# A change to a kernel

A Trainium2 kernel in raw Bass. Each change is traced through the code before it is run; then its result is given, and at the end why.

## The inputs

From the reference program:

~~~python
kernel_name = 'mk_adaln_ffn_d2_seqx_r4_6dad5e'
~~~

The reference program's inputs, by name, type and shape:

~~~text
x: float32 [8, 256, 1024]
itok_B_0_7: int32 [8]
itok_B_0_23: int32 [8]
L0_cond_W: float32 [1024, 1024]
L0_cond_Wr: float32 [8, 1024]
L0_cond_A: float32 [8, 16, 1024]
L0_cond_B: float32 [8, 1024, 16]
L0_ffn_route_w: float32 [8, 1024]
L0_ffn_A: float32 [8, 16, 1024]
L0_ffn_Bw: float32 [8, 1024, 16]
L1_cond_W: float32 [1024, 1024]
L1_cond_b: float32 [1024]
L1_cond_lora_As: float32 [32, 1024, 16]
L1_cond_lora_Bs: float32 [32, 16, 1024]
L1_ffn_W_base: float32 [1024, 1024]
L1_ffn_b_base: float32 [1024]
L1_ffn_W_router: float32 [8, 1024]
L1_ffn_A: float32 [8, 16, 1024]
L1_ffn_B: float32 [8, 1024, 16]
~~~

## The kernel

This version passes the check below. Parts that the changes do not touch are left out, as marked.

~~~python
from contextlib import ExitStack
import concourse.bass as bass
from concourse import mybir
P = 128
F32 = mybir.dt.float32
F32R = mybir.dt.float32r
U32 = mybir.dt.uint32
I32 = mybir.dt.int32
ALU = mybir.AluOpType
ACT = mybir.ActivationFunctionType
NB, TPB, K, E, R, D = 8, 2, 8, 8, 16, 1024
ER = E * R
RC = E + ER
MC = RC + D
ZC = R + RC
DW = 256
SW = (R + MC - DW) // 2
KH = K // 2
Y_OF = [(0, DW - ZC), (DW - ZC, SW), (DW - ZC + SW, SW)]
CHUNKS = [(0, DW - R), (DW - R, SW), (DW - R + SW, SW)]
def adaln_ffn(nc, xT, lang_ids, slot_ids, W0, R0, A0, B0, Bw, W1, b1, lora_As, lora_Bs, F0, F1, F2, b_base, B1, out):
    C0C = ER + E + RC
    LANG_BIAS = 5.0
# ... lines 24 to 27 left out
    with ctx:
        def sb(name, shape, dt=F32, where=None):
            return (where or ctx).enter_context(nc.sbuf_tensor(name, shape, dt))
        def twin(name, shape, where=None):
            with ExitStack() as landing:
                raw = sb(f"{name}_raw", shape, where=landing)
            return sb(name, shape, F32R, where), raw
        def sem(name):
# ... lines 36 to 41 stand in the diff
        D0lo = sb("D0lo", [P, RC], F32R)
        Ebuf = sb("Ebuf", [96, RC], F32R)
        asraw = sb("asraw", [P, K, R])
        ws_hi, ws = [sb("ws_hi0", [P, D], F32R)], [twin("ws_lo0", [P, D])]
# ... lines 46 to 48 left out
        ws_lo = [t for t, _ in ws]
        ybuf = [sb(f"ybuf{i}", [P, D]) for i in range(2)]
        x_raw0 = sb("x_raw0", [P, 2 * D])
        ident = sb("ident", [P, P])
        iota = sb("iota", [P, E])
        ids = sb("ids", [1, 2 * NB], I32)
        lang = sb("lang", [P, NB], I32)
        langf = sb("langf", [P, NB])
        bias = sb("bias", [P, NB * E])
# ... lines 58 to 60 left out
        hg, wh, wz = sb("hg", [P, ER]), sb("wh", [P, ER]), sb("wz", [P, ER])
# ... lines 62 to 65 left out
        def gate_tiles(n):
            return dict(lg=sb(f"lg{n}", [P, E]), mx=sb(f"mx{n}", [P, 8]), ix=sb(f"ix{n}", [P, 8], U32),
                        ixf=sb(f"ixf{n}", [P, 2]), ex=sb(f"ex{n}", [P, 1]), den=sb(f"den{n}", [P, 1]),
# ... lines 69 to 86 stand in the diff
            with ExitStack() as raw:
                G_raw.append(sb(f"G_raw{p}", [P, 7, 2, SW], where=raw))
            G.append(sb(f"G{p}", [P, 7, 2, SW], F32R))
        right_factors(0)
        Mdir = sb("Mdir", [P, 2, K, DW], F32R)
# ... lines 92 to 101 stand in the diff
                Wb_of[c] = [sb(f"WbThi{c}", [P, K, CHUNKS[c][1]], F32R, second),
                            *twin(f"WbTlo{c}", [P, K, CHUNKS[c][1]], second)]
        B1Thi, (B1Tlo, B1raw) = ws_hi[0], ws[0]
# ... lines 105 to 113 left out
        banks = ctx.enter_context(nc.psum_tensor("banks", [P, 8, 512], F32))
        p0, pt = banks[:, 3, :], banks[:, 4, :]
# ... lines 116 to 118 left out
        pt_h1, pt_hg, pt_wz, pt_wh = (pt[:, P * i:P * (i + 1)] for i in range(4))
        ident_ready = sem("ident_ready")
        gp_step = sem("gp_step")
# ... lines 122 to 138 stand in the diff
        acc_step = sem("acc_step")
        bias_done, brow_hi, brow_lo = sem("bias_done"), sem("brow_hi"), sem("brow_lo")
        w1_hi, w1_lo = sem("w1_hi"), sem("w1_lo")
        m_done, m_hi, m_lo = sem("m_done"), sem("m_hi"), sem("m_lo")
        g_hi, g_lo, m_kept = sem("g_hi"), sem("g_lo"), sem("m_kept")
# ... lines 144 to 148 left out
        xT_hi, xT_lo = sem("xT_hi"), sem("xT_lo")
# ... lines 150 to 156 left out
        z0_done, wh_ready, twh_done = sem("z0_done"), sem("wh_ready"), sem("twh_done")
        whT_hi, whT_lo = sem("whT_hi"), sem("whT_lo")
        x1w_done, x1_sum = sem("x1w_done"), sem("x1_sum")
        m_ident, x2_in = sem("m_ident"), [sem(f"x2_in{i}") for i in range(2)]
# ... lines 161 to 169 left out
        def rows(t, k):
            return t[:, k * P:(k + 1) * P]
# ... lines 172 to 178 left out
        def split_of(hi, lo, k):
            return rows(hi, k), rows(lo, k)
        M_BANKS = [0, 5]
        M_ROWS = [p + par * KH for p in range(KH) for par in range(2)]
        LAST = K - 2
        def m_psum(par, c):
            n = CHUNKS[c][1]
# ... lines 186 to 191 stand in the diff
            return G[p][:, which, 0, :], G[p][:, which, 1, :]
        def right_raw(p, which):
            return G_raw[p][:, which, 1, :]
        def direct(which, row):
            return Mdir[:, which, row, R:DW]
        def m_lo_at(s, step):
            return 7 * (s // 2) + 3 * (s % 2) + step if s < 4 else 11 + s
        def m_hi_at(s, step):
            return 3 * s + step if s < 4 else 9 + s
        BIAS_PARTS = [(0, 400, 0), (400, 400, 5), (800, MC - 800, 0)]
# ... lines 202 to 219 stand in the diff
            return raw[:, i * D + j * KH * P:i * D + (j + 1) * KH * P]
        def left_of(turn):
            return dict(A11=LX[turn], A21=LY[turn], A12=LZ, A22=LV,
                        S1=LY[1 - turn], S2=LX[1 - turn], S3=LY[turn], S4=LX[turn])
        A_ORDER = [("A11", 0, 0, 2), ("A21", 1, 0, 4), ("A12", 0, 1, 5), ("A22", 1, 1, 3)]
# ... lines 225 to 231 left out
            if not isinstance(n, int) or n > 0:
                eng.wait_ge(s, n)
        @block.sync
# ... lines 235 to 284 stand in the diff
                for p, src in blocks:
                    sp.dma_start(Ebuf[p:p + R, :].bitcast(F32), src[bass.ds(b * R, R), 0:RC]).then_inc(e_in, 16)
            def load_fb(b):
                for p, src in blocks:
                    sp.dma_start(Fbuf[p:p + R, :].bitcast(F32), src[bass.ds(b * R, R), RC:MC]).then_inc(f_in, 16)
            def load_as(b, guard):
                slot = sp.value_load(ids[0:1, bass.ds(NB + b, 1)], min_val=0, max_val=lora_As.shape[0] - 1)
# ... lines 292 to 294 left out
                    sp.wait_ge(as_lo, b)
                sp.dma_start(asraw[:, :, :], src).then_inc(as_in, 16)
            def load_x(b, half, raw):
# ... lines 298 to 305 stand in the diff
            sp.dma_start(fe_hi_dram[P:P + 1, :], b_acc[0:1, :]).then_inc(fe_stored, 16)
            sp.dma_start(fe_lo_dram[P:P + 1, :], b_acc[32:33, :]).then_inc(fe_stored, 16)
            sp.wait_ge(fe_stored, 64)
            sp.wait_ge(memsets_done, 2)
            load_e(0)
            for p, src in blocks[0:2]:
                sp.dma_start(Ebuf[p + R:p + R + 1, :].bitcast(F32), src[P:P + 1, 0:RC]).then_inc(e_in, 16)
            sp.wait_ge(m_done, m_count(LAST, 2))
# ... lines 314 to 316 left out
            for p, src in blocks[0:2]:
                sp.dma_start(Fbuf[p + R:p + R + 1, :].bitcast(F32), src[P:P + 1, RC:MC]).then_inc(f_in, 16)
# ... lines 319 to 363 left out
        def _(gp):
# ... lines 365 to 396 left out
            def slot(b, turn, has_a, has_n):
# ... lines 398 to 404 left out
                if has_n:
                    gp.wait_ge(wh_ready, a + 2)
# ... lines 407 to 413 left out
            slot(NB - 1, 1, False, False)
        @block.scalar
        def _(act):
# ... lines 417 to 453 stand in the diff
                act.wait_ge(landed, nth)
                for h in range(2):
                    act.activation(half_of(xs[0], h), raw_block(raw, half, h), ACT.Copy).then_inc(xT_hi, 1)
            def exp0(t):
                act.wait_ge(max0_ready, t + 1)
                act.activation(G0["ex"][:, :], G0["mx"][:, 0:1], ACT.Exp, bias=G0["mx"][:, 1:2], scale=-1.0)\
                   .then_inc(exp0_ready, 1)
# ... lines 461 to 464 left out
            def hgT_part(t):
                wait_earlier(act, z0_done, t)
                hi_half(thg_done, t + 1, hgThi[:, :], pt_hg, hgT_hi)
            def whT_part(t, half):
                wait_earlier(act, x1w_done, (t - half) * 2)
                hi_half(twh_done, t + 1, whThi[:, half * P:(half + 1) * P], pt_wh, whT_hi)
# ... lines 471 to 495 left out
            def y_c11(b):
# ... lines 497 to 499 left out
                act.activation(ybuf[0][:, y0:y0 + n], ca, ACT.Copy).then_inc(y_act, 1)
# ... lines 501 to 506 left out
            def as_part(b):
                act.wait_ge(as_in, b * 16 + 16)
                wait_earlier(act, h1_done, b * 2)
                act.activation(Mdir[:, 0, :, 0:R], asraw[:, :, :], ACT.Copy).then_inc(as_hi, 1)
            def keep_fe(c):
# ... lines 512 to 540 stand in the diff
                keep(direct(0, row), m_psum(par, 0), m_hi)
                if p == 2:
                    keep(m_raw[:, 2 * par, :], m_psum(par, 1), m_kept)
                    keep(m_raw[:, 2 * par + 1, :], m_psum(par, 2), m_kept)
                elif par == 0:
                    keep(right(p, B11)[0], m_psum(par, 1), m_hi)
                    keep(right_raw(p, T3), m_psum(par, 2), m_hi)
                    act.wait_ge(m_lo, m_lo_at(s, 3))
# ... lines 549 to 643 left out
        def _(dve):
            def lo(out_, src, hi, scale=1.0):
                return dve.scalar_tensor_tensor(out=out_, in0=src, scalar=scale, in1=hi.bitcast(F32),
                                                op0=ALU.mult, op1=ALU.subtract)
# ... lines 648 to 700 stand in the diff
            def spread(out_, h, g):
                return dve.tensor_tensor(out_.rearrange("p (e r) -> p e r", e=E), h.rearrange("p (e r) -> p e r", e=E),
                                         g[:, :].unsqueeze(2).broadcast_to([P, E, R]), ALU.mult)
            def gates0(t, b, meanwhile=None):
                dve.wait_ge(p0_done, t + 1)
                dve.tensor_tensor(G0["lg"][:, :], p0[:, ER:ER + E], bias[:, bass.ds(b * E, E)], ALU.add).then_inc(lg0_ready, 1)
                iota_there()
                dve.wait_ge(lg0_ready, t + 1)
                gates_from(G0, G0["lg"][:, :], t, g0_step, max0_ready, exp0_ready, meanwhile)
                wait_earlier(dve, thg_done, t)
                spread(hg[:, :], p0[:, 0:ER], G0["g"]).then_inc(hg_ready, 1)
# ... lines 712 to 765 left out
            def hgT_part(t):
                dve.wait_ge(hgT_hi, t + 1)
                lo(hgTlo[:, :], pt_hg, hgThi[:, :]).then_inc(hgT_lo, 1)
            def whT_part(t, half):
                dve.wait_ge(whT_hi, t + 1)
                s = slice(half * P, (half + 1) * P)
                lo(whTlo[:, s], pt_wh, whThi[:, s]).then_inc(whT_lo, 1)
# ... lines 773 to 775 left out
            def x1_add(q, g, raw, bank=x1w):
                dve.wait_ge(x1w_done, q * 4 + g + 1)
                dve.tensor_tensor(raw_quarter(raw, g), by_half(bank), raw_quarter(raw, g), ALU.add).then_inc(x1_sum, 1)
# ... lines 779 to 837 left out
            def hs_part(t, half):
# ... lines 839 to 843 left out
                lo(hs[:, 64:64 + R], zd[half][:, 0:R], hs[:, 0:R]).then_inc(hs_ready, 1)
            def as_part(b):
                dve.wait_ge(as_hi, b + 1)
                lo(Mdir[:, 1, :, 0:R], asraw[:, :, :], Mdir[:, 0, :, 0:R]).then_inc(as_lo, 1)
            def keep_fe(c):
# ... lines 849 to 879 stand in the diff
                        nth = 2 * k + n
                        dve.wait_ge(acc_step, 3 * nth + c - 1 if nth else 1)
                        dve.scalar_tensor_tensor(out=b_acc[:, c0:c0 + w], in0=Wb_of[c][n][:, k, :].bitcast(F32),
                                                 scalar=bcol[:, k:k + 1], in1=b_acc[:, c0:c0 + w],
                                                 op0=ALU.mult, op1=ALU.add).then_inc(acc_step, 1)
            def add_ident(s):
                par, row = s % 2, M_ROWS[s]
                parts = y_parts(row)
                dve.wait_ge(m_done, m_count(s, parts[-1][0]))
                for c, at, o0, n in parts:
                    diag = m_psum(par, c)[:, at:at + n]
                    ins = dve.tensor_tensor(diag, diag, ident[:, o0:o0 + n], ALU.add)
                ins.then_inc(m_ident, 1)
            def sub(out_, a, b, ready):
                return dve.tensor_tensor(out_, a, b, ALU.subtract).then_inc(ready, 1)
            def lo_right(p, which, src, ready=None):
                hi, low = right(p, which)
# ... lines 897 to 906 stand in the diff
                    dve.wait_ge(m_hi, m_hi_at(s, 2))
                    lo_right(p, B11, m_psum(par, 1), m_lo)
                    dve.wait_ge(m_hi, m_hi_at(s, 3))
                    sub(right_raw(p, T1), right_raw(p, T3), m_psum(par, 1), m_lo)
                elif p < 2:
                    dve.wait_ge(m_hi, m_hi_at(s, 3))
# ... lines 913 to 916 left out
                    dve.wait_ge(m_lo, m_lo_at(s, 3))
                    sub(right_raw(p, T4), m_psum(par, 1), right_raw(p, T2), m_lo)
# ... lines 919 to 926 stand in the diff
            as_part(0)
            for c, (c0, n, _) in enumerate(BIAS_PARTS):
# ... lines 929 to 1031 left out
        @block.tensor
        def _(pe):
            def three(out_, l, r, start, stop, **kw):
# ... lines 1035 to 1069 stand in the diff
                    ins = three(p0[:, 0:C0C], left(k), (C0hi[:, k, :], C0lo[:, k, :]),
                                k == 0, k == K - 1, skip_group_check=True)
                ins.then_inc(p0_done, 1)
            def turn_small(s, nth, dst, src, done):
                pe.wait_ge(s, nth)
                pe.transpose(dst, src, ident[:, :]).then_inc(done, 1)
            def add_lora0(t):
                pe.wait_ge(hgT_lo, t + 1)
                three(p0[:, ER + E:C0C], (hgThi[:, :], hgTlo[:, :]), (D0hi[:, :], D0lo[:, :]), False, True,
                      skip_group_check=True).then_inc(z0_done, 1)
            def ffn0(q, g, bank):
                for n in range(2):
# ... lines 1082 to 1150 stand in the diff
            m_chunk(0, 1)
            pe.wait_ge(acc_step, 1 + 6 * K)
            pe.wait_ge(gp_step, 3)
            pe.wait_ge(m_lo, m_lo_at(K - 1, 1))
            def bias_part(c):
                c0, n, _ = BIAS_PARTS[c]
                pe.matmul(bias_psum(c), ones[:, :], b_acc[:, c0:c0 + n], start=True, stop=True).then_inc(bias_done, 1)
# ... lines 1158 to 1169 left out
            def slot(b, turn, has_a, has_n, first=False):
                m, a, n, q = b * 2, b * 2 + 2, b * 2 + 4, b + 1
                left = left_of(turn)
                PRODUCTS = [("A11", B11, ca, True), ("S2", T2, cb, True), ("A22", T4, ce, True), ("S1", T1, cd, True),
# ... lines 1174 to 1322 left out
def kernel(**inputs):
# ... lines 1324 to 1331 left out
    def by_er(t):
        return t.transpose(0, 2, 1).reshape(ER, D)
    ffn1 = by_c(_np.concatenate([W_router, A1.reshape(ER, D), Wb]))
# ... lines 1335 to 1341 stand in the diff
        Bw=by_er(Bw),
        W1=W1.reshape(K, P, K, P).transpose(2, 1, 0, 3).reshape(K, P, D),
# ... lines 1344 to 1352 stand in the diff
    arrays, args = {}, []
    for name, t in laid.items():
        a = _np.ascontiguousarray(t)
        arrays[f"in_{name}_dram"] = a
        args.append(nc.dram_tensor(f"in_{name}_dram", a.shape, _mybir.dt.from_np(a.dtype), kind="ExternalInput").ap())
# ... lines 1358 to 1361 left out
~~~

## The check

Each version is built for the chip and then run in the instruction-level simulator with its race detector on. The run must end, and the outputs must be finite and agree with the reference within bounds. A version can fail by a data race, a semaphore race, a deadlock, NaN or inf, wrong values, a read of memory that it has not written, or a refusal by the build. The simulator fills memory that was never written with NaN and refuses most reads of bytes that still belong to an earlier tile.

## Change 1, to the kernel above

~~~diff
--- before.py
+++ after.py
@@ -36,6 +36,8 @@
             return ctx.enter_context(nc.semaphore(name))
         C0hi = sb("C0hi", [P, K, C0C], F32R)
         C0lo, C0raw = twin("C0lo", [P, K, C0C])
+        with ExitStack() as adapters:
+            b0hi, (b0lo, b0raw) = sb("b0hi", [P, D], F32R, adapters), twin("b0lo", [P, D], adapters)
         BwThi = sb("BwThi", [P, D], F32R)
         BwTlo, BwTraw = twin("BwTlo", [P, D])
         D0hi = sb("D0hi", [P, RC], F32R)
@@ -69,18 +71,6 @@
                         w=sb(f"w{n}", [P, 2]), ga=sb(f"ga{n}", [P, E]), gb=sb(f"gb{n}", [P, E]),
                         g=sb(f"g{n}", [P, E]))
         G0, G1, GT = gate_tiles("c"), gate_tiles("f"), gate_tiles("t")
-        with ExitStack() as first:
-            R0T, R0raw = twin("R0T", [P, K, 2 * RC], first)
-            R0Thi, R0Tlo, R0raw = R0T[:, :, 0:RC], R0T[:, :, RC:2 * RC], R0raw[:, :, RC:2 * RC]
-            b0hi, (b0lo, b0raw) = sb("b0hi", [P, D], F32R, first), twin("b0lo", [P, D], first)
-            w0s_hi, w0s = list(ws_hi), list(ws)
-            for i in range(2, K):
-                w0s_hi.append(sb(f"w0s_hi{i}", [P, D], F32R, first))
-                w0s.append(twin(f"w0s_lo{i}", [P, D], first))
-            w0s_lo, w0raw = [t for t, _ in w0s], [raw for _, raw in w0s]
-            hsum = [sb(f"c0_sum{i}", [P, 4 * RC], where=first) for i in range(2)]
-            bshi, (bslo, bsraw) = sb("bshi", [P, D], F32R, first), twin("bslo", [P, D], first)
-        xT_first = [w0s_hi[2:4], w0s_lo[2:4]]
         w1raw = x_raw1[:, D:2 * D]
         G, G_raw = [], []
         def right_factors(p):
@@ -92,10 +82,22 @@
         with ExitStack() as fe:
             fe_keep = [sb("fe_keep_hi", [P, MC], F32R, fe), sb("fe_keep_lo", [P, MC], F32R, fe)]
         with ExitStack() as fold:
-            b_acc, m_raw = sb("b_acc", [P, MC], where=fold), sb("m_raw", [P, 4, SW], where=fold)
+            b_acc = sb("b_acc", [P, MC], where=fold)
+            with ExitStack() as second_tile:
+                xT_second = [sb("xT_second_hi", [P, D], F32R, second_tile), sb("xT_second_lo", [P, D], F32R, second_tile)]
+            m_raw = sb("m_raw", [P, 4, SW], where=fold)
         slot_u = [sb(f"left{i}", [P, 2, KH * P], F32R) for i in range(3)]
         hsT = [sb(f"hsT{i}", [96, P], F32R) for i in range(2)]
+        with ExitStack() as first:
+            R0T, R0raw = twin("R0T", [P, K, 2 * RC], first)
+            R0Thi, R0Tlo, R0raw = R0T[:, :, 0:RC], R0T[:, :, RC:2 * RC], R0raw[:, :, RC:2 * RC]
+            bs_hi_t, (bs_lo_t, bs_place) = sb("bs_hi_t", [P, D], F32R, first), twin("bs_lo_t", [P, D], first)
+            with ExitStack() as landing:
+                bs_raw = sb("bs_raw", [P, D], where=landing)
+            w0s_hi, w0s = sb("w0s_hi", [P, D], F32R, first), twin("w0s_lo", [P, D], first)
         right_factors(1)
+        W0_RING = [(w0s_hi, *w0s), (ws_hi[0], *ws[0]), (ws_hi[1], *ws[1]), (bs_hi_t, bs_lo_t, bs_place)]
+        xT_first = [[w0s_hi, w0s[0]], xT_second]
         with ExitStack() as second:
             Wb_of = [None, None, None]
             for c in (1, 2, 0):
@@ -122,17 +124,17 @@
         memsets_done = sem("memsets_done")
         bias_step = sem("bias_step")
         ids_in, lang_in, bcol_in, bbase_in = sem("ids_in"), sem("lang_in"), sem("bcol_in"), sem("bbase_in")
-        r0_in, r0_hi, r0_lo = [sem(f"r0_in{i}") for i in range(2)], sem("r0_hi"), sem("r0_lo")
-        w0_half_in, w0_in = sem("w0_half_in"), [sem(f"w0_in{i}") for i in range(K)]
-        w0_hi, w0_lo, w0_used = sem("w0_hi"), sem("w0_lo"), sem("w0_used")
+        r0_in, r0_hi, r0_lo = sem("r0_in"), sem("r0_hi"), sem("r0_lo")
+        w0_in, w0_hi, w0_lo = [sem(f"w0_in{i}") for i in range(K)], sem("w0_hi"), sem("w0_lo")
+        wf_in, wf_hi, wf_lo = [sem(f"wf_in{i}") for i in range(5)], sem("wf_hi"), sem("wf_lo")
         b0_in, b0_hi, b0_lo = sem("b0_in"), sem("b0_hi"), sem("b0_lo")
         bs_in, bs_hi, bs_lo = sem("bs_in"), sem("bs_hi"), sem("bs_lo")
         a0_in, a0_hi, a0_lo = sem("a0_in"), sem("a0_hi"), sem("a0_lo")
         x0_in = [sem(f"x0_in{i}") for i in range(2)]
-        f_raw_in, f_hi, f_lo = [sem(f"f_raw_in{i}") for i in range(5)], sem("f_hi"), sem("f_lo")
+        f_raw_in, f_hi, f_lo = [sem(f"f_raw_in{i}") for i in range(11)], sem("f_hi"), sem("f_lo")
         w1_in, bw_in, bw_hi, bw_lo = sem("w1_in"), sem("bw_in"), sem("bw_hi"), sem("bw_lo")
         b1_in, b1_hi, b1_lo = sem("b1_in"), sem("b1_hi"), sem("b1_lo")
-        c0_done = sem("c0_done")
+        c0_used = sem("c0_used")
         c0_half, c0_sum, c0_hi, c0_lo = sem("c0_half"), sem("c0_sum"), sem("c0_hi"), sem("c0_lo")
         d0w_done, d0w_hi, d0w_lo = sem("d0w_done"), sem("d0w_hi"), sem("d0w_lo")
         fe_done, fe_hi, fe_lo, fe_stored = sem("fe_done"), sem("fe_hi"), sem("fe_lo"), sem("fe_stored")
@@ -186,6 +188,8 @@
             at = 512 - n if c == 0 else 0
             return banks[:, M_BANKS[par] + c, at:at + n]
         def m_count(s, c):
+            if s < 2:
+                return 2 * c + s + 1
             return 3 * s + c + 1 if s < LAST else 3 * LAST + 2 * c + s - LAST + 1
         B11, B21, B22, T1, T2, T3, T4 = range(7)
         def right(p, which):
@@ -202,18 +206,28 @@
         def bias_psum(c):
             _, n, bank = BIAS_PARTS[c]
             return banks[:, bank, 0:n]
-        c0_sums = [t[:, :].rearrange("p (k c) -> p k c", k=4) for t in hsum]
-        X1W_FIRST = [banks[:, 5, :], banks[:, 6, :], p0, pt]
-        F_PARTS = [(0, 0, K), (1, 0, KH), (1, KH, K), (2, 0, KH), (2, KH, K)]
+        C0_BANKS = [3, 5, 3, 5]
+        d0w = banks[:, 7, 0:RC]
+        def c0_sum_of(g):
+            return C0raw[:, 2 * g:2 * g + 2, ER + E:C0C]
+        def c0_pair(g, part):
+            return banks[:, C0_BANKS[g]:C0_BANKS[g] + 2, part * RC:(part + 1) * RC]
+        X1W_FIRST = [p0, pt, p0, pt]
+        WF_PARTS = [(0, 0, 2), (0, 2, 4), (1, 0, 4), (0, 4, 8), (1, 4, 8)]
+        def wf_part(i, t):
+            s, k0, k1 = WF_PARTS[i]
+            return t[s][:, k0 * P:k1 * P]
+        ws_place = [raw for _, raw in ws]
+        F_PARTS = [(0, 0, 2), (0, 2, 4), (0, 4, K), *((c, k, k + 2) for c in (1, 2) for k in range(0, K, 2))]
         def f_part(i, which):
             c, k0, k1 = F_PARTS[i]
             return Wb_of[c][which][:, k0:k1, :]
-        def r0_part(t, g):
-            return t[:, g * KH:(g + 1) * KH, :]
         def a0_part(t):
             return t[:, :, 0:RC]
-        def adapters(t, k):
-            return t[:, k::K]
+        def by_batch(t):
+            return t[:, :].rearrange("p (n k) -> p k n", k=K)
+        def k_first(t):
+            return t[:, :].rearrange("p (k n) -> p k n", k=K)
         def half_of(t, h):
             return t[:, h * KH * P:(h + 1) * KH * P]
         def raw_block(raw, i, j):
@@ -235,50 +249,61 @@
         def _(sp):
             def load(dst, src, s):
                 return sp.dma_start(dst, src).then_inc(s, 16)
-            def load_r0(g):
-                load(r0_part(R0raw, g), R0[:, g * KH:(g + 1) * KH, :], r0_in[g])
             def load_f(i):
                 c, k0, k1 = F_PARTS[i]
-                load(f_part(i, 2), (F0, F1, F2)[c][k0 // KH if c else 0], f_raw_in[i])
+                load(f_part(i, 2), (F0, F1, F2)[c][k0 // 2] if c else F0[:, k0:k1, :], f_raw_in[i])
+            def load_wf(i):
+                s, k0, k1 = WF_PARTS[i]
+                load(wf_part(i, ws_place), W1[M_ROWS[s]][:, k0 * P:k1 * P], wf_in[i])
             def load_w1(s):
                 load(w1raw, W1[M_ROWS[s]], w1_in)
-            load_r0(0)
-            for h in range(2):
-                half = slice(h * D // 2, (h + 1) * D // 2)
-                load(w0raw[0][:, half], W0[0:P, half], w0_in[0] if h else w0_half_in)
-            load(w0raw[1][:, :], W0[P:2 * P, :], w0_in[1])
-            load_r0(1)
-            for j in range(2, K):
-                load(w0raw[j][:, :], W0[j * P:(j + 1) * P, :], w0_in[j])
-            load(b0raw[:, :], B0, b0_in)
-            load(a0_part(C0raw), A0, a0_in)
-            load(x_raw0[:, 0:D], xT[0, :, 0:D], x0_in[0])
+            def load_w0(j):
+                load(W0_RING[j % 4][2][:, :], W0[j], w0_in[j])
+            load_wf(0)
             load_f(0)
+            load_f(1)
+            load_wf(1)
+            load_wf(2)
+            load_wf(3)
+            load_f(2)
+            load_wf(4)
+            for i in range(3, 11):
+                load_f(i)
             sp.wait_ge(ids_in, 32)
             for b in range(NB):
                 slot = sp.value_load(ids[0:1, NB + b:NB + b + 1], min_val=0, max_val=lora_Bs.shape[0] - 1)
-                load(bsraw[:, b * P:(b + 1) * P], lora_Bs[bass.ds(slot, 1), :, :].rearrange("s p c -> p (s c)"), bs_in)
-            load_w1(0)
-            load_f(1)
-            load_f(2)
-            load(x_raw0[:, D:2 * D], xT[0, :, D:2 * D], x0_in[1])
-            load_f(3)
-            load_f(4)
-            load(BwTraw[:, :], Bw, bw_in)
+                load(bs_raw[:, b * P:(b + 1) * P], lora_Bs[bass.ds(slot, 1), :, :].rearrange("s p c -> p (s c)"), bs_in)
+            load(R0raw, R0, r0_in)
+            load_w0(0)
+            load(b0raw[:, :], B0, b0_in)
+            load(a0_part(C0raw), A0, a0_in)
+            for half in range(2):
+                load(x_raw0[:, half * D:(half + 1) * D], xT[0, :, half * D:(half + 1) * D], x0_in[half])
+            load_w1(2)
             load(bcol[:, :], b1, bcol_in)
             load(x_raw1[:, 0:D], xT[1, :, 0:D], x2_in[0])
-            sp.wait_ge(w1_hi, 1)
-            sp.wait_ge(w1_lo, 1)
-            load_w1(1)
+            sp.wait_ge(m_done, m_count(0, 2))
+            load_w0(1)
+            sp.wait_ge(m_done, m_count(1, 2))
+            load_w0(2)
+            sp.wait_ge(fe_done, 3)
+            load_w0(3)
+            sp.wait_ge(d0w_done, 1)
+            load(BwTraw[:, :], Bw, bw_in)
+            sp.wait_ge(c0_used, 1)
+            load_w0(4)
             sp.wait_ge(fe_hi, 3)
             sp.wait_ge(fe_lo, 3)
             sp.dma_start(fe_hi_dram[0:P, :], fe_keep[0][:, :].bitcast(F32)).then_inc(fe_stored, 16)
             sp.dma_start(fe_lo_dram[0:P, :], fe_keep[1][:, :].bitcast(F32)).then_inc(fe_stored, 16)
+            for j in range(5, K):
+                sp.wait_ge(c0_used, j - 3)
+                load_w0(j)
             sp.wait_ge(acc_step, 1)
             load(b_acc[0:1, RC:MC], b_base.rearrange("(a o) -> a o", a=1), bbase_in)
-            for s in range(2, K):
-                sp.wait_ge(w1_hi, s)
-                sp.wait_ge(w1_lo, s)
+            for s in range(3, K):
+                sp.wait_ge(w1_hi, s - 2)
+                sp.wait_ge(w1_lo, s - 2)
                 load_w1(s)
             blocks = [(0, fe_hi_dram), (32, fe_lo_dram), (64, fe_hi_dram)]
             def load_e(b):
@@ -298,8 +323,8 @@
                 load(raw[:, half * D:(half + 1) * D], xT[bass.ds(b, 1), :, half * D:(half + 1) * D]
                      .rearrange("b p c -> p (b c)"), x_in[half])
             load_as(0, False)
-            sp.wait_ge(w1_hi, K)
-            sp.wait_ge(w1_lo, K)
+            sp.wait_ge(w1_hi, K - 2)
+            sp.wait_ge(w1_lo, K - 2)
             load(x_raw1[:, D:2 * D], xT[1, :, D:2 * D], x2_in[1])
             sp.wait_ge(brow_hi, 3)
             sp.wait_ge(brow_lo, 3)
@@ -417,37 +442,21 @@
             def hi_half(done, nth, dst, src, ready):
                 act.wait_ge(done, nth)
                 act.activation(dst, src, ACT.Copy).then_inc(ready, 1)
-            def r0_split(g):
-                hi_half(r0_in[g], 16, r0_part(R0Thi, g), r0_part(R0raw, g), r0_hi)
             def f_split(i):
                 hi_half(f_raw_in[i], 16, f_part(i, 0), f_part(i, 2), f_hi)
+            def wf_split(i):
+                hi_half(wf_in[i], 16, wf_part(i, ws_hi), wf_part(i, ws_place), wf_hi)
+            def w0_split(j):
+                hi, _, raw = W0_RING[j % 4]
+                hi_half(w0_in[j], 16, hi[:, :], raw[:, :], w0_hi)
             def x_first(half):
-                hi_half(x0_in[half], 16, xT_first[0][half][:, :], x_raw0[:, half * D:(half + 1) * D], xT_hi)
+                hi_half(x0_in[half], 16, xT_first[half][0][:, :], x_raw0[:, half * D:(half + 1) * D], xT_hi)
             def w1_split(s):
-                hi_half(w1_in, 16 * (s + 1), ws_hi[s % 2][:, :], w1raw, w1_hi)
-            r0_split(0)
-            for h in range(2):
-                hi_half(w0_in[0] if h else w0_half_in, 16, half_of(w0s_hi[0], h), half_of(w0raw[0], h), w0_hi)
-            hi_half(w0_in[1], 16, w0s_hi[1][:, :], w0raw[1][:, :], w0_hi)
-            r0_split(1)
-            for j in range(2, K):
-                hi_half(w0_in[j], 16, w0s_hi[j][:, :], w0raw[j][:, :], w0_hi)
-            hi_half(b0_in, 16, b0hi[:, :], b0raw[:, :], b0_hi)
+                hi_half(w1_in, 16 * (s - 1), ws_hi[s % 2][:, :], w1raw, w1_hi)
             def c0_half_part(g):
-                hi_half(c0_done, g + 1, c0_sums[g], banks[:, 4 * g:4 * g + 4, RC:2 * RC], c0_half)
+                hi_half(c0_used, 2 * g + 2, c0_sum_of(g), c0_pair(g, 1), c0_half)
             def c0_part(g):
-                hi_half(c0_sum, g + 1, C0hi[:, 4 * g:4 * g + 4, ER + E:C0C], c0_sums[g], c0_hi)
-            hi_half(a0_in, 16, a0_part(C0hi), a0_part(C0raw), a0_hi)
-            c0_half_part(0)
-            act.wait_ge(c0_done, 2)
-            x_first(0)
-            c0_half_part(1)
-            c0_part(0)
-            hi_half(bs_in, 16 * NB, bshi[:, :], bsraw[:, :], bs_hi)
-            c0_part(1)
-            f_split(0)
-            act.wait_ge(d0w_done, 1)
-            act.activation(D0hi[:, :], p0[:, 0:RC], ACT.Copy, scale=2.0).then_inc(d0w_hi, 1)
+                hi_half(c0_sum, g + 1, C0hi[:, 2 * g:2 * g + 2, ER + E:C0C], c0_sum_of(g), c0_hi)
             def xT_part(t, half, raw, landed, nth):
                 if not isinstance(t, int) or t > 2:
                     act.wait_ge(p0_done, t)
@@ -512,29 +521,76 @@
                 c0, n = CHUNKS[c]
                 act.wait_ge(fe_done, c + 1)
                 act.activation(fe_keep[0][:, c0:c0 + n], m_psum(0, c), ACT.Copy, scale=2.0).then_inc(fe_hi, 1)
-            f_split(1)
-            exp0(0)
-            w1_split(0)
-            keep_fe(0)
-            f_split(2)
-            hgT_part(0)
-            f_split(3)
-            x_first(1)
-            f_split(4)
-            whT_part(0, 0)
-            keep_fe(1)
-            hi_half(bw_in, 16, BwThi[:, :], BwTraw[:, :], bw_hi)
-            exp0(1)
-            keep_fe(2)
-            hgT_part(1)
-            w1_split(1)
-            whT_part(1, 1)
-            act.wait_ge(w1_lo, 2)
-            act.wait_ge(fe_stored, 32)
             def keep(out_, src, ready):
                 act.activation(out_, src, ACT.Copy).then_inc(ready, 1)
-            for s in range(LAST):
+            wf_split(0)
+            f_split(0)
+            f_split(1)
+            wf_split(1)
+            wf_split(2)
+            wf_split(3)
+            f_split(2)
+            wf_split(4)
+            for i in range(3, 11):
+                f_split(i)
+            hi_half(bs_in, 16 * NB, k_first(bs_hi_t), by_batch(bs_raw), bs_hi)
+            hi_half(r0_in, 16, R0Thi, R0raw, r0_hi)
+            act.wait_ge(bs_lo, 1)
+            w0_split(0)
+            hi_half(b0_in, 16, b0hi[:, :], b0raw[:, :], b0_hi)
+            hi_half(a0_in, 16, a0_part(C0hi), a0_part(C0raw), a0_hi)
+            act.wait_ge(m_ident, 1)
+            keep(direct(0, M_ROWS[0]), m_psum(0, 0), m_hi)
+            keep(right(0, B11)[0], m_psum(0, 1), m_hi)
+            act.wait_ge(m_done, m_count(0, 2))
+            keep(right_raw(0, T3), m_psum(0, 2), m_hi)
+            act.wait_ge(m_lo, m_lo_at(0, 3))
+            keep(right(0, T1)[0], right_raw(0, T1), g_hi)
+            w0_split(1)
+            act.wait_ge(m_ident, 2)
+            keep(direct(0, M_ROWS[1]), m_psum(1, 0), m_hi)
+            keep(right(0, B21)[0], m_psum(1, 1), m_hi)
+            keep(right(0, B22)[0], m_psum(1, 2), m_hi)
+            for nth, which in enumerate((T3, T2, T4)):
+                act.wait_ge(m_lo, m_lo_at(1, 2 + nth))
+                keep(right(0, which)[0], right_raw(0, which), g_hi)
+            keep_fe(0)
+            w0_split(2)
+            keep_fe(1)
+            keep_fe(2)
+            act.wait_ge(d0w_done, 1)
+            act.activation(D0hi[:, :], d0w, ACT.Copy, scale=2.0).then_inc(d0w_hi, 1)
+            w0_split(3)
+            c0_half_part(0)
+            w0_split(4)
+            c0_part(0)
+            w0_split(5)
+            c0_half_part(1)
+            w0_split(6)
+            c0_part(1)
+            w0_split(7)
+            act.wait_ge(c0_used, 5)
+            x_first(0)
+            c0_half_part(2)
+            w1_split(2)
+            c0_part(2)
+            c0_half_part(3)
+            c0_part(3)
+            act.wait_ge(c0_used, K - 1)
+            w1_split(3)
+            hi_half(bw_in, 16, BwThi[:, :], BwTraw[:, :], bw_hi)
+            act.wait_ge(fe_stored, 32)
+            x_first(1)
+            exp0(0)
+            hgT_part(0)
+            for s in range(2, LAST):
                 par, row, p = s % 2, M_ROWS[s], s // 2
+                if s == 3:
+                    whT_part(0, 0)
+                    exp0(1)
+                    hgT_part(1)
+                if s == 4:
+                    whT_part(1, 1)
                 act.wait_ge(m_ident, s + 1)
                 act.wait_ge(m_done, m_count(s, 2))
                 w1_split(s + 2)
@@ -648,53 +704,39 @@
             def lo_in(hi_ready, nth, low, raw, hi, ready, scale=1.0):
                 dve.wait_ge(hi_ready, nth)
                 lo(low, raw, hi, scale).then_inc(ready, 1)
-            def r0_split(g):
-                lo_in(r0_hi, g + 1, r0_part(R0Tlo, g), r0_part(R0raw, g), r0_part(R0Thi, g), r0_lo)
             def f_split(i):
                 lo_in(f_hi, i + 1, f_part(i, 1), f_part(i, 2), f_part(i, 0), f_lo)
+            def wf_split(i):
+                lo_in(wf_hi, i + 1, wf_part(i, ws_lo), wf_part(i, ws_place), wf_part(i, ws_hi), wf_lo)
+            def w0_split(j):
+                hi, low, raw = W0_RING[j % 4]
+                lo_in(w0_hi, j + 1, low[:, :], raw[:, :], hi[:, :], w0_lo)
             def x_first(half):
                 dve.wait_ge(xT_hi, half + 1)
-                lo(xT_first[1][half][:, :], x_raw0[:, half * D:(half + 1) * D], xT_first[0][half][:, :]).then_inc(xT_lo, 1)
+                lo(xT_first[half][1][:, :], x_raw0[:, half * D:(half + 1) * D], xT_first[half][0][:, :]).then_inc(xT_lo, 1)
             def w1_split(s):
-                dve.wait_ge(w1_hi, s + 1)
+                dve.wait_ge(w1_hi, s - 1)
                 lo(ws_lo[s % 2][:, :], w1raw, ws_hi[s % 2][:, :]).then_inc(w1_lo, 1)
             dve.memset(hs[:, :].bitcast(F32), 0.0).then_inc(bias_step, 1)
             dve.memset(Ebuf[:, :].bitcast(F32), 0.0).then_inc(memsets_done, 1)
             dve.wait_ge(bias_step, 1)
             dve.memset(hs[:, R:R + 1].bitcast(F32), 1.0).then_inc(memsets_done, 1)
             dve.memset(hs[:, 32 + R:32 + R + 1].bitcast(F32), 1.0).then_inc(bias_step, 1)
-            r0_split(0)
-            for h in range(2):
-                lo_in(w0_hi, h + 1, half_of(w0s_lo[0], h), half_of(w0raw[0], h), half_of(w0s_hi[0], h), w0_lo)
-            lo_in(w0_hi, 3, w0s_lo[1][:, :], w0raw[1][:, :], w0s_hi[1][:, :], w0_lo)
-            dve.wait_ge(lang_in, 16)
-            dve.tensor_copy(langf[:, :], lang[:, :]).then_inc(bias_step, 1)
-            dve.wait_ge(bias_step, 3)
-            dve.wait_ge(gp_step, 2)
-            for b in range(NB):
-                dve.tensor_scalar(bias[:, b * E:(b + 1) * E], iota[:, :], langf[:, b:b + 1], LANG_BIAS,
-                                  ALU.is_equal, ALU.mult).then_inc(bias_step, 1)
-            r0_split(1)
-            for j in range(2, K):
-                lo_in(w0_hi, j + 2, w0s_lo[j][:, :], w0raw[j][:, :], w0s_hi[j][:, :], w0_lo)
-            lo_in(b0_hi, 1, b0lo[:, :], b0raw[:, :], b0hi[:, :], b0_lo)
             def c0_add(g):
                 dve.wait_ge(c0_half, g + 1)
-                dve.tensor_tensor(c0_sums[g], banks[:, 4 * g:4 * g + 4, 0:RC], c0_sums[g], ALU.add).then_inc(c0_sum, 1)
-            def c0_rest(g):
-                dve.wait_ge(c0_hi, g + 1)
-                at = slice(4 * g, 4 * g + 4)
-                lo(C0lo[:, at, ER + E:C0C], c0_sums[g], C0hi[:, at, ER + E:C0C]).then_inc(c0_lo, 1)
-            lo_in(a0_hi, 1, a0_part(C0lo), a0_part(C0raw), a0_part(C0hi), a0_lo)
-            c0_add(0)
-            x_first(0)
-            c0_add(1)
-            c0_rest(0)
-            lo_in(bs_hi, 1, bslo[:, :], bsraw[:, :], bshi[:, :], bs_lo)
-            c0_rest(1)
-            f_split(0)
-            dve.wait_ge(d0w_hi, 1)
-            lo(D0lo[:, :], p0[:, 0:RC], D0hi[:, :], 2.0).then_inc(d0w_lo, 1)
+                dve.tensor_tensor(c0_sum_of(g), c0_pair(g, 0), c0_sum_of(g), ALU.add).then_inc(c0_sum, 1)
+            def c0_part(g):
+                k = slice(2 * g, 2 * g + 2)
+                lo_in(c0_hi, g + 1, C0lo[:, k, ER + E:C0C], c0_sum_of(g), C0hi[:, k, ER + E:C0C], c0_lo)
+            def language_bias():
+                dve.wait_ge(lang_in, 16)
+                dve.tensor_copy(langf[:, :], lang[:, :]).then_inc(bias_step, 1)
+                dve.wait_ge(bias_step, 3)
+                dve.wait_ge(gp_step, 2)
+                for b in range(NB):
+                    dve.tensor_scalar(bias[:, b * E:(b + 1) * E], iota[:, :], langf[:, b:b + 1], LANG_BIAS,
+                                      ALU.is_equal, ALU.mult).then_inc(bias_step, 1)
+                dve.wait_ge(bias_step, 3 + NB)
             G_STEPS = 8
             def iota_there():
                 dve.wait_ge(gp_step, 2)
@@ -849,31 +891,6 @@
                 c0, n = CHUNKS[c]
                 dve.wait_ge(fe_hi, c + 1)
                 lo(fe_keep[1][:, c0:c0 + n], m_psum(0, c), fe_keep[0][:, c0:c0 + n], 2.0).then_inc(fe_lo, 1)
-            dve.wait_ge(bias_step, 3 + NB)
-            gates0(0, 0, lambda: f_split(1))
-            w1_split(0)
-            keep_fe(0)
-            f_split(2)
-            hgT_part(0)
-            f_split(3)
-            top1(0)
-            x_first(1)
-            f_split(4)
-            whT_part(0, 0)
-            keep_fe(1)
-            lo_in(bw_hi, 1, BwTlo[:, :], BwTraw[:, :], BwThi[:, :], bw_lo)
-            gates0(1, 0)
-            keep_fe(2)
-            hgT_part(1)
-            top1(1)
-            w1_split(1)
-            whT_part(1, 1)
-            dve.wait_ge(fe_stored, 32)
-            dve.memset(b_acc[:, :], 0.0).then_inc(acc_step, 1)
-            for g in range(4):
-                x1_add(0, g, x_raw0, X1W_FIRST[g])
-            dve.wait_ge(bcol_in, 16)
-            dve.wait_ge(bbase_in, 16)
             def b_times(k):
                 for n in range(2):
                     for c, (c0, w) in enumerate(CHUNKS):
@@ -897,10 +914,11 @@
                 ins = lo(low, src, hi)
                 if ready:
                     ins.then_inc(ready, 1)
-            for s in range(LAST):
+            def fold_rows(s):
                 par, row, p = s % 2, M_ROWS[s], s // 2
                 add_ident(s)
-                w1_split(s + 2)
+                if s > 1:
+                    w1_split(s + 2)
                 dve.wait_ge(m_hi, m_hi_at(s, 1))
                 lo(direct(1, row), m_psum(par, 0), direct(0, row)).then_inc(m_lo, 1)
                 if p < 2 and par == 0:
@@ -919,8 +937,77 @@
                     for nth, which in enumerate((T1, T3, T2, T4)):
                         dve.wait_ge(g_hi, 4 * p + nth + 1)
                         lo_right(p, which, right_raw(p, which), g_lo)
-                for k in ((s,), (4, 5), (6, 7))[max(0, s - 3)]:
-                    b_times(k)
+            wf_split(0)
+            f_split(0)
+            f_split(1)
+            wf_split(1)
+            wf_split(2)
+            wf_split(3)
+            f_split(2)
+            wf_split(4)
+            for i in range(3, 11):
+                f_split(i)
+            lo_in(bs_hi, 1, k_first(bs_lo_t), by_batch(bs_raw), k_first(bs_hi_t), bs_lo)
+            lo_in(r0_hi, 1, R0Tlo, R0raw, R0Thi, r0_lo)
+            w0_split(0)
+            lo_in(b0_hi, 1, b0lo[:, :], b0raw[:, :], b0hi[:, :], b0_lo)
+            lo_in(a0_hi, 1, a0_part(C0lo), a0_part(C0raw), a0_part(C0hi), a0_lo)
+            dve.wait_ge(ident_ready, 1)
+            fold_rows(0)
+            w0_split(1)
+            fold_rows(1)
+            keep_fe(0)
+            w0_split(2)
+            language_bias()
+            keep_fe(1)
+            keep_fe(2)
+            dve.wait_ge(d0w_hi, 1)
+            lo(D0lo[:, :], d0w, D0hi[:, :], 2.0).then_inc(d0w_lo, 1)
+            w0_split(3)
+            c0_add(0)
+            w0_split(4)
+            c0_part(0)
+            w0_split(5)
+            c0_add(1)
+            w0_split(6)
+            c0_part(1)
+            w0_split(7)
+            x_first(0)
+            c0_add(2)
+            w1_split(2)
+            c0_part(2)
+            c0_add(3)
+            c0_part(3)
+            dve.wait_ge(fe_stored, 32)
+            dve.memset(b_acc[:, :], 0.0).then_inc(acc_step, 1)
+            w1_split(3)
+            lo_in(bw_hi, 1, BwTlo[:, :], BwTraw[:, :], BwThi[:, :], bw_lo)
+            x_first(1)
+            gates0(0, 0)
+            hgT_part(0)
+            dve.wait_ge(bcol_in, 16)
+            dve.wait_ge(bbase_in, 16)
+            b_times(0)
+            top1(0)
+            fold_rows(2)
+            whT_part(0, 0)
+            gates0(1, 0)
+            hgT_part(1)
+            b_times(1)
+            top1(1)
+            fold_rows(3)
+            whT_part(1, 1)
+            for g in range(2):
+                x1_add(0, g, x_raw0, X1W_FIRST[g])
+            b_times(2)
+            fold_rows(4)
+            for g in range(2, 4):
+                x1_add(0, g, x_raw0, X1W_FIRST[g])
+            for k in range(3, 6):
+                b_times(k)
+            fold_rows(5)
+            for k in range(6, K):
+                b_times(k)
             for s in (LAST, K - 1):
                 dve.wait_ge(m_hi, m_hi_at(s, 1))
                 lo(direct(1, M_ROWS[s]), m_psum(s % 2, 0), direct(0, M_ROWS[s])).then_inc(m_lo, 1)
@@ -1035,35 +1122,6 @@
                 pe.matmul(out_, l[0], r[0], start=start, stop=False, **kw)
                 pe.matmul(out_, l[0], r[1], start=False, stop=False, **kw)
                 return pe.matmul(out_, l[1], r[0], start=False, stop=stop, **kw)
-            def c0_step(j, k):
-                for n, w in enumerate(split_of(w0s_hi[j], w0s_lo[j], k)):
-                    ins = pe.matmul(banks[:, k, 0:2 * RC], w, R0T[:, j, :], start=j == 0 and n == 0,
-                                    stop=j == K - 1 and n == 1)
-                return ins
-            pe.wait_ge(ident_ready, 1)
-            for _ in range(10):
-                pe.matmul(pt[:, 0:P], ident[:, :], ident[:, :], start=True, stop=True, skip_group_check=True)
-            pe.wait_ge(r0_lo, 1)
-            for j in range(K - 2):
-                if j == KH:
-                    pe.wait_ge(r0_lo, 2)
-                pe.wait_ge(w0_lo, j + 2 if j else 1)
-                for k in range(K):
-                    if j == 0 and k == KH:
-                        pe.wait_ge(w0_lo, 2)
-                    ins = c0_step(j, k)
-                ins.then_inc(w0_used, 1)
-            for half in range(2):
-                for j in (K - 2, K - 1):
-                    pe.wait_ge(w0_lo, j + 2)
-                    for k in range(half * KH, half * KH + KH):
-                        ins = c0_step(j, k)
-                ins.then_inc(c0_done, 1)
-            pe.wait_ge(b0_lo, 1)
-            pe.wait_ge(c0_sum, 1)
-            for j in range(K):
-                ins = three(p0[:, 0:RC], split_of(b0hi, b0lo, j), (R0Thi[:, j, :], R0Tlo[:, j, :]), j == 0, j == K - 1)
-            ins.then_inc(d0w_done, 1)
             def small0(t, left, landed):
                 pe.wait_ge(xT_lo, landed)
                 for k in range(K):
@@ -1082,69 +1140,101 @@
                     ins = three(bank[:, n * 2 * P:(n + 1) * 2 * P], split_of(BwThi, BwTlo, 2 * g + n),
                                 (whThi[:, :], whTlo[:, :]), n == 0, n == 1, skip_group_check=True)
                 ins.then_inc(x1w_done, 1)
-            def fe_steps(s0, s1):
-                for step in range(s0, s1):
-                    c, k = step // K, step % K
-                    c0, n = CHUNKS[c]
-                    ins = three(m_psum(0, c), (adapters(bshi, k), adapters(bslo, k)),
-                                (Wb_of[c][0][:, k, :], Wb_of[c][1][:, k, :]), k == 0, k == K - 1)
-                    if k == K - 1:
-                        ins.then_inc(fe_done, 1)
-            def first_tile(half):
-                return lambda k: (rows(xT_first[0][half], k), rows(xT_first[1][half], k))
-            def m_chunk(par, c, between=None):
-                for k in range(K):
-                    if between and k == KH:
-                        between()
+            def first_tile(t):
+                return lambda k: (rows(xT_first[t][0], k), rows(xT_first[t][1], k))
+            def m_steps(par, c, k0, k1):
+                for k in range(k0, k1):
                     ins = three(m_psum(par, c), split_of(ws_hi[par], ws_lo[par], k),
                                 (Wb_of[c][0][:, k, :], Wb_of[c][1][:, k, :]), k == 0, k == K - 1)
-                ins.then_inc(m_done, 1)
+                if k1 == K:
+                    ins.then_inc(m_done, 1)
+            def m_chunk(par, c):
+                m_steps(par, c, 0, K)
+            pe.wait_ge(wf_lo, 1)
+            pe.wait_ge(f_lo, 1)
+            m_steps(0, 0, 0, 2)
+            pe.wait_ge(f_lo, 2)
+            pe.wait_ge(wf_lo, 2)
+            m_steps(0, 0, 2, 4)
+            pe.wait_ge(wf_lo, 3)
+            m_steps(1, 0, 0, 4)
+            pe.wait_ge(wf_lo, 4)
+            pe.wait_ge(f_lo, 3)
+            m_steps(0, 0, 4, K)
+            pe.wait_ge(wf_lo, 5)
+            m_steps(1, 0, 4, K)
+            for k in range(0, K, 2):
+                pe.wait_ge(f_lo, 4 + k // 2)
+                for par in range(2):
+                    m_steps(par, 1, k, k + 2)
+            for k in range(0, K, 2):
+                pe.wait_ge(f_lo, 8 + k // 2)
+                m_steps(0, 2, k, k + 2)
+            m_chunk(1, 2)
+            pe.wait_ge(bs_lo, 1)
+            pe.wait_ge(m_lo, m_lo_at(0, 1))
+            for c in range(3):
+                if c == 1:
+                    pe.wait_ge(m_lo, m_lo_at(0, 3))
+                for k in range(K):
+                    ins = three(m_psum(0, c), split_of(bs_hi_t, bs_lo_t, k),
+                                (Wb_of[c][0][:, k, :], Wb_of[c][1][:, k, :]), k == 0, k == K - 1)
+                ins.then_inc(fe_done, 1)
+            pe.wait_ge(b0_lo, 1)
+            pe.wait_ge(r0_lo, 1)
+            pe.wait_ge(m_lo, m_lo_at(1, 4))
+            for j in range(K):
+                ins = three(d0w, split_of(b0hi, b0lo, j), (R0Thi[:, j, :], R0Tlo[:, j, :]), j == 0, j == K - 1)
+            ins.then_inc(d0w_done, 1)
+            for k in range(K):
+                pe.wait_ge(w0_lo, k + 1)
+                if k in (4, 6):
+                    pe.wait_ge(c0_sum, k // 2 - 1)
+                for j in range(K):
+                    for n, w in enumerate(split_of(W0_RING[k % 4][0], W0_RING[k % 4][1], j)):
+                        ins = pe.matmul(banks[:, C0_BANKS[k // 2] + k % 2, 0:2 * RC], w, R0T[:, j, :],
+                                        start=j == 0 and n == 0, stop=j == K - 1 and n == 1)
+                ins.then_inc(c0_used, 1)
+            pe.wait_ge(w1_lo, 1)
+            pe.wait_ge(fe_lo, 3)
+            m_chunk(0, 0)
             pe.wait_ge(a0_lo, 1)
-            pe.wait_ge(c0_lo, 2)
+            pe.wait_ge(c0_lo, 4)
             pe.wait_ge(d0w_lo, 1)
             small0(0, first_tile(0), 1)
-            pe.wait_ge(bs_lo, 1)
-            pe.wait_ge(f_lo, 1)
-            fe_steps(0, K)
-            pe.wait_ge(f_lo, 2)
-            fe_steps(K, 12)
-            pe.wait_ge(w1_lo, 1)
-            pe.wait_ge(fe_lo, 1)
-            m_chunk(0, 0)
+            m_chunk(0, 1)
+            pe.wait_ge(ident_ready, 1)
             turn_small(hg_ready, 1, pt_hg, hg[:, :], thg_done)
-            pe.wait_ge(f_lo, 3)
-            fe_steps(12, 2 * K)
+            m_chunk(0, 2)
             add_lora0(0)
-            pe.wait_ge(f_lo, 4)
-            fe_steps(2 * K, 20)
+            pe.wait_ge(w1_lo, 2)
+            m_chunk(1, 0)
             turn_small(wh_ready, 1, pt_wh, wh[:, :], twh_done)
             small0(1, first_tile(1), 2)
-            pe.wait_ge(f_lo, 5)
-            fe_steps(20, 3 * K)
-            pe.wait_ge(fe_lo, 2)
-            m_chunk(0, 1)
+            m_chunk(1, 1)
             turn_small(hg_ready, 2, pt_hg, hg[:, :], thg_done)
-            pe.wait_ge(fe_lo, 3)
-            m_chunk(0, 2, lambda: add_lora0(1))
-            turn_small(wh_ready, 2, pt_wh, wh[:, :], twh_done)
-            pe.wait_ge(bw_lo, 1)
-            pe.wait_ge(whT_lo, 2)
-            for g in range(4):
-                ffn0(0, g, X1W_FIRST[g])
-            pe.wait_ge(w1_lo, 2)
-            for c in range(3):
-                if c < 2:
-                    pe.wait_ge(x1_sum, 1 + c)
-                m_chunk(1, c)
-            for s in range(2, LAST):
-                pe.wait_ge(w1_lo, s + 1)
+            m_chunk(1, 2)
+            add_lora0(1)
+            for s in range(4, LAST):
+                pe.wait_ge(w1_lo, s - 1)
                 pe.wait_ge(m_lo, m_lo_at(s - 2, 1))
                 m_chunk(s % 2, 0)
+                if s == 4:
+                    turn_small(wh_ready, 2, pt_wh, wh[:, :], twh_done)
                 pe.wait_ge(m_lo, m_lo_at(s - 2, 3 + s % 2))
                 m_chunk(s % 2, 1)
+                if s == 4:
+                    pe.wait_ge(bw_lo, 1)
+                    pe.wait_ge(whT_lo, 2)
+                    ffn0(0, 0, X1W_FIRST[0])
+                    ffn0(0, 1, X1W_FIRST[1])
                 m_chunk(s % 2, 2)
+                if s == 4:
+                    for g in range(2, 4):
+                        pe.wait_ge(x1_sum, g - 1)
+                        ffn0(0, g, X1W_FIRST[g])
             for s in (LAST, K - 1):
-                pe.wait_ge(w1_lo, s + 1)
+                pe.wait_ge(w1_lo, s - 1)
                 pe.wait_ge(m_lo, m_lo_at(s - 2, 1))
                 m_chunk(s % 2, 0)
             pe.wait_ge(m_kept, 2)
@@ -1335,7 +1425,7 @@
     f0, f1, f2 = (ffn1[:, :, c0:c0 + n] for c0, n in CHUNKS)
     laid = dict(
         xT=x.reshape(NB, TPB, P, K, P).transpose(0, 4, 1, 3, 2).reshape(NB, P, TPB * D),
-        lang_ids=lang_ids, slot_ids=slot_ids, W0=W0,
+        lang_ids=lang_ids, slot_ids=slot_ids, W0=W0.reshape(K, P, K, P).transpose(2, 1, 0, 3).reshape(K, P, D),
         R0=by_c(_np.concatenate([route_w, A0f.reshape(ER, D)])),
         A0=by_c(_np.concatenate([A0c.reshape(ER, D), Wr0])),
         B0=B0.reshape(E, K, P, R).transpose(2, 1, 0, 3).reshape(P, D),
@@ -1344,9 +1434,9 @@
         b1=b1.reshape(K, P).T,
         lora_As=lora_As.reshape(-1, K, P, R).transpose(0, 2, 1, 3).reshape(-1, P, K * R),
         lora_Bs=lora_Bs.reshape(-1, R, K, P).transpose(0, 3, 1, 2).reshape(-1, P, R * K),
-        F0=f0[None],
-        F1=_np.stack([f1[:, 0:KH], f1[:, KH:K]]),
-        F2=_np.stack([f2[:, 0:KH], f2[:, KH:K]]),
+        F0=f0,
+        F1=_np.stack([f1[:, k:k + 2] for k in range(0, K, 2)]),
+        F2=_np.stack([f2[:, k:k + 2] for k in range(0, K, 2)]),
         b_base=b_base,
         B1=by_er(B1))
     nc = _bacc.Bacc("TRN2", target_bir_lowering=False, num_devices=1, dynamic_dma_scratch_size=2048)
~~~

### Trace

1. The hunks, in order.
 - Tiles: b0hi/b0lo move to a stack `adapters` that closes before BwThi. The old `first` stack goes. `xT_second` is nested in `fold` between b_acc and m_raw. A new `first` stack (R0T, bs tiles, bs_raw, w0s) opens after hsT and closes before `right_factors(1)` and `second`.
 - Semaphores: r0_in becomes single; wf_*, c0_used and f_raw_in[11] are new.
 - `m_count` gains s < 2. C0 moves to banks 3 to 6, d0w to bank 7, X1W_FIRST to p0/pt.
 - SP, ACT, DVE and PE orders are rewritten; the host re-lays W0, F0, F1 and F2.

2. Semaphore totals for M rows. PE computes chunk order (0,0),(1,0), then par 0 and par 1 of c=1, then (0,2),(1,2). `m_count(s,c)=2c+s+1` gives 1,2,3,4,5,6, matching. In c=1, k=6 par 0 ends before par 1: 3 then 4. Rows 2 and 3 then run c 0,1,2 each: counts 7 to 12, equal to 3s+c+1. Closed.

3. Weight and F loads. wf parts are (0,0:2),(0,2:4),(1,0:4),(0,4:8),(1,4:8); f parts 0..2 are chunk 0, 3..6 chunk 1, 7..10 chunk 2. PE waits f_lo 4+k//2 for chunk 1 and 8+k//2 for chunk 2. The first is part 3, hence count 4; the last is part 10, count 11. `wf_lo` 1..5 precede the matching k ranges: `m_steps(1,0,0,4)` after 3 needs f parts 0 and 1, already waited. `ws_place` is the released landing tile of ws_lo, so raw and lo share bytes under twin and DVE overwrites in place; the previous code did likewise with `w0raw`. Is element order kept? The same pattern reads and writes, so in-place is elementwise.

4. The bias-like `b_s` fold: `bs_raw` is a landing tile released before w0s_hi/w0s_lo. So bs_raw overlaps w0s_hi [P,D], its successor in the stack. `load_w0(0)` writes W0_RING[0][2], the raw of w0s_lo. Placement question: twin("w0s_lo") comes after w0s_hi, so raw lies after bs_raw, at a separate place. w0s_hi is written by ACT `w0_split(0)`, after `act.wait_ge(bs_lo, 1)`, when DVE has finished bs_raw. Closed by that wait.

5. `first` overlaps G1 and `second`. R0T and its neighbours are 8·2·136·4 = 8704 bytes, bs 8192, w0s 8192: 25088 in all. G1 is 7·2·SW·4 with ZC=152, MC=1160, SW=(16+1160−256)/2=460: 25760 bytes. G1 therefore covers all of `first`, and `second` starts after G1, clear of it. Raw G1 is written for p=1, that is rows 2 and 3. But `right_factors(1)` is allocated after `first` closes, so who writes G1 first? ACT/DVE row 2 keep(right(1,B11)), after m_done for row 2.

6. Are the readers of `first` finished by then? R0T and W0_RING[0], [3] are read by C0 matmuls, which precede row 2's matmuls in PE order, so m_done(2,1) covers PE. ACT and DVE splits of W0 completed, since PE waited w0_lo. xT_first[0]=[w0s_hi,w0s_lo] is read by `small0(0)` on PE, between m_chunk(0,0) and m_chunk(0,1) of row 2. ACT's row-2 keep of B11 waits `m_done` m_count(2,2), after `act.wait_ge(m_ident,3)`; small0(0) precedes m_chunk(0,2), so it is over. The Trainium skill states matmuls complete in program order. Closed.

7. x_first(0) overwrites w0s_hi, whose last C0 use is k=4 (ring slot 0). ACT waits `c0_used >= 5`, exactly k=4's increment. DVE's x_first waits xT_hi, following it.

8. xT_second lies in `fold`, between b_acc and m_raw. It is nested and closed before m_raw, so m_raw (4·460·4=7360 bytes) overlaps xT_second (8192). m_raw is written when p == 2 (rows 4, 5); small0(1) runs in row 3's stretch before those m_done. Does xT_second's tail of 832 bytes reach slot_u? slot_u is used in later slots, beyond this. fe_keep precedes `fold` in a closed stack, so b_acc [P,1160]·4=4640 and xT_second overlap fe_keep_hi/lo (9280 bytes). xT_second covers 4640 to 12832, so it overlaps fe_keep_lo and beyond. ACT waits `fe_stored >= 32` before x_first(1); DVE memset waits the same. Both stores must then finish. Closed.

9. W0 ring slots 1 and 2 reuse ws_hi/ws_lo, whose readers are rows 0 and 1. `load_w0(1)` waits m_done(0,2)=5, and load_w0(2) waits m_done(1,2)=6. ACT w0_split(1) writes ws_hi[0] after w0_in[1], hence after. Slot 3 is the bs tiles: load_w0(3) waits fe_done 3, so the PE reads are done. load_w0(4) waits c0_used 1 (k=0), and j uses j−3: j=5 waits 2, j=7 waits 4. Each matches slot j%4's preceding use.

10. w1 reuse: w1_split(2) writes ws_hi[0], which ring slot 1 (k=1, 5) uses. On ACT, `c0_half_part(2)` waits c0_used 6 (2·2+2), that is k=5 done. w1_split(3) writes ws_hi[1], ring slot 2 (k=2, 6); ACT waits c0_used 7. DVE's lo follows w1_hi. w1_in: load_w1(2) first gives 16, ACT waits 16·(s−1)=16. Then load_w1(3) waits w1_hi 1, w1_lo 1. x_raw1's second half is w1raw, unchanged.

11. C0 banks. k=0..7 go to banks 3,4,5,6,3,4,5,6. k=4 waits c0_sum 1, k=6 waits c0_sum 2. c0_sum 1 requires DVE to have read pair 0 (part 0) and ACT part 1 before, via c0_half. So bank 3/4 is free at k=4. But before c0, banks 5 and 6,7 held row 1: M_BANKS[1]=5, chunks 0..2. PE waits `m_lo_at(1,4)` = 7·0+3+4 = 7 before d0w in bank 7. Row 0 yields 3 (m_lo_at(0,3)=3) and row 1: lo of direct at 4, then further. Printed DVE lines 913–916 are left out; seven per pair accords with m_lo_at(2,·)=7. Row 1's reads by ACT (B21, B22 at m_hi steps) precede these sub steps.

12. Bank 7 and later. d0w is written by PE, then ACT D0hi, DVE D0lo read it; row 3's chunk 2 overwrites bank 7 long after small0(0) waits d0w_lo. Row 2 uses banks 0..2: PE waits fe_lo 3, and fe's ACT keep comes before. Row 3 uses banks 5 to 7: m_chunk(1,0) follows `c0_lo 4`. p0 is bank 3, pt bank 4: small0(0) writes p0 after c0_lo 4, when all C0 sums are read; turn_small uses pt after that. Closed.

13. fe writes M_BANKS[0] after row 0. fe c=0 waits m_lo 1: DVE's direct lo done, ACT's keep earlier. c=1 waits m_lo 3; T3's ACT copy of chunk 2 and the B11 lo are then done. DVE sub T1 reads m_psum(0,1) with ACT's T3: m_lo step 3 signals it. Closed. Could ACT reading bank 1 and DVE reading bank 1 coincide? For row 0: ACT `keep(right(0,B11)[0], m_psum(0,1))` awaits only m_ident 1, whose DVE add waits m_done of `parts[-1][0]`.

14. That one needs care. ACT in the old loop waited `m_done m_count(s,2)` before keeps; now chunk 1 is read after m_ident 1 alone. M_ROWS[0]=0, whose y_parts start at column 0, and Y_OF[0] has width 256−152=104, so a 128-wide row 0 covers chunks 0 and 1. Its last part is c=1, so m_ident 1 implies m_done(0,1)=3. For row 1, M_ROWS[1]=4: columns 512..639; Y_OF[1] ends at 104+460=564, so the parts are in chunks 1 and 2, last c=2, implying m_done 6. Both cover the reads.

15. DVE's sub writes T1 into right_raw(0), while ACT then keeps T1's hi after m_lo_at(0,3); g_hi order is T1 then T3, T2, T4. DVE's g loop expects T1, T3, T2, T4 at 4p+1..4. Match. DVE row 0 direct lo follows m_hi_at(0,1)=1 (bank 0); B11 lo after m_hi 2 reads bank 1 while ACT reads bank 2. Clean.

16. C0raw as sum storage: `c0_sum_of` uses columns ER+E.. of C0raw, the raw of C0lo. Since twin frees raw, C0lo shares those bytes; c0_part writes lo in place there. a0 columns 0..RC=136 equal ER+E=136, disjoint. The adapter b0 tiles overlap BwThi/BwTlo: b0hi(4096), b0lo(4096) against BwThi, BwTlo. load Bw waits d0w_done, so b0's readers are finished, and b0 splits are earlier. ACT BwThi write waits bw_in. Closed.

17. Small path. gates0(0) waits p0_done 1; hgT_part waits thg_done. ACT order: exp0(0), hgT_part(0), loop s=2: m_ident 3. DVE: gates0(0), hgT, b_times(0), top1(0), fold_rows(2). PE: small0(0), m(0,1), turn hg, m(0,2), add_lora0(0) waits hgT_lo 1, m(1,0), turn wh needing wh_ready after top1. At s=2 ACT does `w1_split(4)`, needing load_w1(4), which waits w1_hi 2, w1_lo 2. DVE w1_split(3) is before. PE's m(1,0) waits w1_lo 2. ACT's s=3 whT_part(0,0) waits twh_done 1; DVE whT after fold_rows(2). PE small0(1) needs xT_lo 2: ACT x_first(1) earlier. No cycle. p0 reuse in small0(1): its wait is only xT_lo; the earlier p0 readers were gates0 (hg) and top1(0), and twh/wh_ready follows top1.

18. x1: ffn0(0,0..1) into p0, pt after whT_lo 2; whT_part(1,1) on DVE follows fold_rows(3). ffn g=2,3 wait x1_sum 1, 2; DVE x1_add(0..1) before b_times(2). PE m(0,1) at s=4 waits m_lo_at(2,3)=10, from fold_rows(2). No cycle. x_raw0 is read by x_first and later summed in place, after. b_times acc_step count 3·nth+c−1 with in-order k, unaffected; PE reads Wb while DVE reads it, read-only. SP: BwT loaded before fe store; fe_hi needs keep_fe, before D0. load_w0(4) before fe stores needs c0_used 1, which needs w0_lo 1, r0_lo; independent of fe_stored. Closed.

19. Space: w0s, hsum and bs tiles removed, so growth looks small. The host layouts: W0 index [k][p][j·128+n], read as `split_of(..., j)`, giving lhsT rows j-block, outputs k: the source transpose (2,1,0,3) yields [kcol][p][krow][col], consistent with R0T row j. bs k_first view writes n-index from c=n*K+k, equal to adapters `k::K`. F1 stacks pairs, matching k0//2.

20. Forecast: the riskiest new access is x_first(1) and b_acc's overlay of fe_keep, closed by `act.wait_ge(fe_stored, 32)` and DVE's equal wait. No fault stands on the printed lines; the residual risk is in omitted waits and the `left` tiles' overlays. The version is expected to pass.

Verdict before the run: it passes the check (chance of passing: 71 in 100).

### Result

The version passed the check. It also gave the right result on a Trainium2 chip.

## Why change 1 passed

A near version failed with a data race:

~~~text
RaceCondition: Single-core race (core 0)
WRITE(w0s_hi) without proper synchronization with prior op READ(w0s_hi) which is PE instruction #305, but this WRITE is only synchronized with PE instructions through #304.
Prior Instruction I-3722 :  PE Matmult wait:S[c0_sum]>=1 out=[dt.float32@banks_set+1536:[[4096, 128], [1, 272]]] in=[dt.float32r@R0T_set:[[2176, 128], [1, 272]], dt.float32r@w0s_hi_set:[[1024, 128], [1, 128]]] start_tensor_calc=True stop_tensor_calc=False tile_size=(128, 128) tile_position=(0, 0) 
[cut]
~~~

From that version to this one:

~~~diff
--- before.py
+++ after.py
@@ -570,4 +570,5 @@
             c0_part(1)
             w0_split(7)
+            act.wait_ge(c0_used, 5)
             x_first(0)
             c0_half_part(2)
~~~

The narrowest place is `x_first(0)` on ACT. `xT_first` is `[[w0s_hi, w0s[0]], xT_second]`, so its output goes into `w0s_hi`, the high half of `W0_RING[0]`. With index `k % 4`, PE reads that slot as weights for k = 0 and k = 4.

Before the added line, ACT has waited for `c0_used` at 4 (`c0_half_part(1)`: 2·1+2). `w0_split(7)` adds no more, since its load was issued after `sp.wait_ge(c0_used, j - 3)`, again 4. Four increments mean that k = 0..3 are done. `act.wait_ge(c0_used, 5)` waits for the increment on the last matmul of k = 4. DVE's write of `w0s_lo` follows through `xT_hi`.

The near version lacks only that line. Its message names a write of `w0s_hi` against PE #305, ordered only through #304. The prior matmul carries `wait:S[c0_sum]>=1`, which the code puts at k = 4, and writes at 1536, bank 3 (3·512), with 272 columns (2·RC). That is the first matmul of k = 4.

The deciding rule, from code and message: an overwrite by another engine must wait for a count that covers the slot's last reader. The Trainium skill adds that matmuls complete in program order, so one increment on the last suffices.

The trace in hindsight. Step 7 decided it: it names k = 4 as the last reader of ring slot 0 and the fifth `c0_used` increment as its end, which the near run bears out.

Step 19 is false in "w0s, hsum and bs tiles removed". Only hsum goes entirely: `bs_hi_t`, `bs_lo_t` and `bs_raw` are declared anew, and six extra W0 pairs become one.

Step 5 opens with a false clause, that `first` overlaps `second`: by its own count `first` (25088 bytes) lies within G1 (25760), and `second` starts after G1. Step 8 asks only about a tail of 832 bytes, but `fold` closes before `slot_u` is declared, so by the declared sizes nearly all of `xT_second` shares its bytes with `slot_u`, and its end with `hsT`.

Step 11 for the middle of row 1, step 14 for `y_parts`, step 17 for `wh_ready` following top1, and step 8 for the later use of `slot_u` rest on left-out lines. The pass settles those doubts for the simulator, and the space question for the build. The chip run gave the right result.

To carry over. When a change puts a new tile's data into a slot of a weight ring, find the last matmul that reads the slot and check that the writing engine waits for that matmul's increment or a later matmul's, itself or through another engine's semaphore, and not merely for an earlier count.
